# A change to a kernel

A Trainium2 kernel in Tile for eight cores. Each change is traced through the code before it is run; then its result is given, and at the end why.

## The inputs

From the reference program:

~~~python
kernel_name = 'mk_flamingo_gated_d1_seqx_r4_5e74d6'
~~~

The reference program's inputs, by name, type and shape, before any split over the cores:

~~~text
x: bfloat16 [4, 512, 512]
ctx_2048: bfloat16 [4, 512, 512]
g_xattn: bfloat16 [1]
g_ffn: bfloat16 [1]
L0_xattn_w: bfloat16 [512]
L0_xattn_u: bfloat16 [512]
L0_ffn_ln1_w: bfloat16 [512]
L0_ffn_ln2_w: bfloat16 [512]
L0_ffn_Wq: bfloat16 [512, 512]
L0_ffn_Wk: bfloat16 [512, 512]
L0_ffn_Wv: bfloat16 [512, 512]
L0_ffn_Wo: bfloat16 [512, 512]
L0_ffn_A: bfloat16 [512, 16]
L0_ffn_B: bfloat16 [16, 2048]
L0_ffn_W_in_base: bfloat16 [2048, 512]
L0_ffn_W_up_base: bfloat16 [2048, 512]
L0_ffn_W_down: bfloat16 [512, 2048]
~~~

## The kernel

This version passes the check below. Lines that stand in the diff are not repeated here, as marked.

~~~python
import math
from contextlib import ExitStack
import concourse.bass as bass
import concourse.tile as tile
from concourse import mybir
from concourse.libnrt import (
    PhysicalAddress,
    get_dma_mask_from_physical,
    logical_to_physical_core_id,
)
from concourse.masks import make_identity
BF = mybir.dt.bfloat16
F32 = mybir.dt.float32
ACTF = mybir.ActivationFunctionType
ALU = mybir.AluOpType
AX = mybir.AxisListType
POOL = mybir.EngineType.Pool
PAIR_AXES = ("core_a", "core_b")
# ... lines 19 to 38 stand in the diff
    return logical_to_physical_core_id(base + rank, arm.node_id_4, trn_type="TRN2")
def _send(tc, cc, plan, after=None):
    for arm in tc.SwitchCoreId([POOL]):
        me = arm.logical % 8
# ... lines 43 to 52 stand in the diff
            pa = PhysicalAddress.from_phys(dst_phys)
            transfers.append(
                bass.RemoteDMATransfer(
                    dma_engine_mask=mask,
                    srcs=[src],
                    dsts=[bass.Dst(dst, rid=pa.rid, pnc=pa.pnc, write_sem=sem.sem)],
                    alu_op=bass.HOSTGEN_ALU_COPY,
                )
            )
        if transfers:
            cc.remote_dma_fused(transfers)
        if after is not None:
            after(me)
def kernel(tc, ins, outs):
    nc = tc.nc
    out = outs[0]
    V, S, G, T = nc.vector, nc.scalar, nc.gpsimd, nc.tensor
    with ExitStack() as es:
        big = es.enter_context(tc.sbuf_pool(name="big", bufs=1))
        wk = es.enter_context(tc.sbuf_pool(name="wk", bufs=2))
        ps = es.enter_context(tc.psum_pool(name="ps", bufs=2))
# ... lines 74 to 116 stand in the diff
        ident = bt([128, 128], BF, "ident")
        G.memset(ident[:], 0.0)
        G.affine_select(out=ident[:], in_=ident[:], pattern=[[-1, 128]], compare_op=ALU.not_equal,
                        fill=1.0, base=0, channel_multiplier=1)
        epsb = bt([128, 1], F32, "epsb")
# ... lines 122 to 189 stand in the diff
            V.bn_stats(st[:, t], x_sb[:, t])
            V.bn_aggr(mv[:, t], st[:, t])
# ... lines 192 to 236 stand in the diff
                for j in range(4):
# ... lines 238 to 264 stand in the diff
            return wk.tile([128, 512], F32, name=name, tag="f32", bufs=12)
        def w_scan(ct):
            o = o_t[ct]
            V.tensor_tensor_scan(o[:, 1:513], vt[:, ct:ct + 1].to_broadcast([128, 512]), kT[:, ct], NEG, ALU.add, ALU.max)
            g = f32t("g")
            V.scalar_tensor_tensor(g[:], o[:, 0:512], vt[:, ct:ct + 1], kT[:, ct], ALU.add, ALU.subtract)
            W[ct]["g"] = g
        def w_a2(ct):
            d = W[ct]
            m2, m1 = f32t("m2"), f32t("m1")
            V.tensor_scalar(m2[:], d["g"][:], 0.0, None, ALU.max)
            V.tensor_scalar(m1[:], d["g"][:], 0.0, None, ALU.min)
            d["e2"], d["a2"] = f32t("e2"), f32t("a2_")
            S.activation(d["e2"][:], m2[:], ACTF.Exp, scale=-1.0)
            S.activation(d["a2"][:], m1[:], ACTF.Exp)
            d["ev2"] = f32t("ev2")
            G.tensor_tensor(d["ev2"][:], d["e2"][:], vT[:, ct], ALU.mult)
# ... lines 282 to 302 stand in the diff
            d["rd"] = f32t("rd")
            S.activation(d["rd"][:], ln[:], ACTF.Exp, scale=-1.0)
# ... lines 305 to 313 stand in the diff
            y = wk.tile([128, 512], BF, name="y")
            V.tensor_tensor(y[:], d["dn"][:, 1], d["rd"][:], ALU.mult)
            V.tensor_tensor(x1o[:, ct], y[:], xT[:, ct], ALU.add)
        def w_send(ct):
            sem = (sem_x0, sem_x1)[ct]
            def plan(me):
# ... lines 320 to 373 stand in the diff
        lv = f32t("lv")
        S.activation(lv[:], var[:], ACTF.Ln)
        sc = f32t("sc")
        S.activation(sc[:], lv[:], ACTF.Exp, scale=-0.5)
        scb = bt([128, 512], BF, "scb")
        S.activation(scb[:], lv[:], ACTF.Exp, scale=-0.5)
        xc = [bt([128, 2, 512], BF, f"xc{i}") for i in range(2)]
        xh_t = [bt([128, 2, 512], BF, f"xh{i}") for i in range(2)]
        def xh(dk):
            return xh_t[dk % 2][:, dk // 2]
        for ct in range(2):
            V.tensor_tensor(xc[ct][:], x1r[ct][:], mu[:].unsqueeze(1).to_broadcast([128, 2, 512]), ALU.subtract)
        qT = [bt([128, 512], BF, f"qT{g}") for g in range(2)]
        kTt = [bt([128, 512], BF, f"kT{g}") for g in range(2)]
        V.tensor_tensor(qT[0][:], qk0[:, 0], sc[:], ALU.mult)
        V.tensor_tensor(kTt[0][:], qk0[:, 1], sc[:], ALU.mult)
        for ct in range(2):
            V.tensor_tensor(xh_t[ct][:], xc[ct][:], scb[:].unsqueeze(1).to_broadcast([128, 2, 512]), ALU.mult)
        lr = f32t("lr")
# ... lines 393 to 399 stand in the diff
        zo = bt([128, 4, 256], BF, "zo")
        ST_OFF = {0: 0, 1: 512, 3: 896, 2: 1024}
        pTs = [None] * 4
        mxs = [None] * 4
# ... lines 404 to 413 stand in the diff
                    r = slice(32 * j, 32 * j + 32)
                    T.matmul(p[:, a, c0:c0 + n], lhsT=qT[g][r, qt * 128:(qt + 1) * 128], rhs=kTt[g][r, 0:n],
                             start=(c0 == 0), stop=False)
# ... lines 417 to 423 stand in the diff
                V.tensor_reduce(mm[hg][:, qt, col:col + 33:32], p[:, :, c0:c0 + n], axis=AX.X, op=ALU.max, negate=True)
        def max_t(hg):
            g, js = heads(hg)
            r = slice(32 * js[0], 32 * js[0] + 64)
            p = px([128, 512], BF, "mp")
            for qt in range(4):
                T.transpose(p[:, qt * 128:(qt + 1) * 128], mm[hg][:, qt], ident[:])
# ... lines 431 to 441 stand in the diff
                tot += n
                for a, j in enumerate(js):
                    r = slice(32 * j, 32 * j + 32)
                    T.matmul(p[:, a, c0:c0 + n], lhsT=kTt[g][r, kt * 128:(kt + 1) * 128], rhs=qT[g][r, kt * 128:512],
                             start=(c0 == 0), stop=False)
                for a, j in enumerate(js):
                    r = slice(32 * j, 32 * j + 32)
                    T.matmul(p[:, a, c0:c0 + n], lhsT=sel[r, :], rhs=mxs[hg][r, kt * 128:512],
                             start=False, stop=False)
# ... lines 451 to 458 stand in the diff
            g, js = heads(hg)
            pT = pTs[hg]
            p = px([128, 2, 4, 17], F32, "pvp")
            for a, j in enumerate(js):
                h = 4 * g + j
                for qt in range(4):
                    for kt in range(qt + 1):
                        c0 = ST_OFF[kt] + (qt - kt) * 128
                        T.matmul(p[:, a, qt], lhsT=pT[:, a, c0:c0 + 128], rhs=vaug[:, kt, h], start=(kt == 0), stop=(kt == qt))
            return p
        def pv_norm(hg, p):
            rl = wk.tile([128, 2, 4], F32, name="rl")
            V.reciprocal(rl[:], p[:, :, :, 16])
            att = wk.tile([128, 2, 4, 16], F32, name="att")
            V.tensor_tensor(att[:], p[:, :, :, 0:16], rl[:].unsqueeze(3).to_broadcast([128, 2, 4, 16]), ALU.mult)
            t = acc[hg % 2]
            if hg == 0:
                V.tensor_tensor(t[:], att[:, 0], att[:, 1], ALU.add)
            else:
# ... lines 478 to 506 stand in the diff
            for hh in range(2):
                zz = wk.tile([128, 512], BF, name="zz")
# ... lines 509 to 557 stand in the diff
            b, h = me // 2, me % 2
            return [(2 * b + e, at_r[:, h], at_s[:], sem_at, 8) for e in range(2)]
# ... lines 560 to 575 stand in the diff
        V.tensor_copy(mod[:, :, :, 0:16], mod1[:].unsqueeze(2).to_broadcast([128, 4, 4, 16]))
        p = px([128, 512], BF, "pmt")
        for t in range(4):
# ... lines 579 to 610 stand in the diff
        def send_part(i):
            S.activation(part[i][:], dps[i][:], ACTF.Copy)
            sem = (sem_p0, sem_p1)[i]
            def plan(me):
                return [(me ^ 1, pr[i][:], part[i][:], sem, 8)]
            _send(tc, cc, plan)
            cc.wait_inc(sem, 8, acquire=[pr[i][:]])
# ... lines 618 to 648 stand in the diff
~~~

## The check

Each version is built for the chip and then run in the instruction-level simulator with its race detector on. The run must end, and the outputs must be finite and agree with the reference within bounds. A version can fail by a data race, a semaphore race, a deadlock, NaN or inf, wrong values, a read of memory that it has not written, or a refusal by the build. The simulator fills memory that was never written with NaN and refuses most reads of bytes that still belong to an earlier tile. Tile gives a tile its slot at its first write; tiles of one tag take their slots in the order in which the code first writes them, while other ready work may be reordered; a deadlock over slots is found when the kernel is built.

## Change 1, to the kernel above

~~~diff
--- before.py
+++ after.py
@@ -19,20 +19,22 @@
 NEG = -1e38
 LN_EPS = 1e-5
 RMS_EPS = 1e-6
+SLICE_AXES = ("hbm", "core_a", "core_b")
 def input_shard_spec():
     return {
         "x": (PAIR_AXES, None, None),
         "ctx_2048": (PAIR_AXES, None, "hbm"),
         "L0_xattn_w": ("hbm",),
         "L0_xattn_u": ("hbm",),
-        "L0_ffn_Wq": ("hbm", None),
-        "L0_ffn_Wk": ("hbm", None),
-        "L0_ffn_Wv": ("hbm", None),
+        "L0_ffn_ln1_w": (PAIR_AXES,),
+        "L0_ffn_Wq": ("hbm", PAIR_AXES),
+        "L0_ffn_Wk": ("hbm", PAIR_AXES),
+        "L0_ffn_Wv": ("hbm", PAIR_AXES),
         "L0_ffn_Wo": (None, "hbm"),
-        "L0_ffn_B": (None, "hbm"),
-        "L0_ffn_W_in_base": ("hbm", None),
-        "L0_ffn_W_up_base": ("hbm", None),
-        "L0_ffn_W_down": (None, "hbm"),
+        "L0_ffn_B": (None, SLICE_AXES),
+        "L0_ffn_W_in_base": (SLICE_AXES, None),
+        "L0_ffn_W_up_base": (SLICE_AXES, None),
+        "L0_ffn_W_down": (None, SLICE_AXES),
     }
 def _phys(arm, rank):
     base = arm.logical - arm.logical % 8
@@ -43,10 +45,16 @@
         src_phys = _phys(arm, me)
         taken = 0
         transfers = []
+        todo = []
         for dst_rank, dst, src, sem, count in plan(me):
             dst_phys = _phys(arm, dst_rank)
-            free = get_dma_mask_from_physical(src_phys, dst_phys) & ~taken
-            pick = [e for e in range(16) if free >> e & 1][:count]
+            todo.append((get_dma_mask_from_physical(src_phys, dst_phys), dst_phys, dst, src, sem, count))
+        narrow = 0xFFFF
+        for t in todo:
+            narrow &= t[0]
+        for allowed, dst_phys, dst, src, sem, count in sorted(todo, key=lambda t: bin(t[0]).count("1")):
+            free = [e for e in range(16) if (allowed & ~taken) >> e & 1]
+            pick = sorted(free, key=lambda e: (narrow >> e & 1, e))[:count]
             assert len(pick) == count
             mask = sum(1 << e for e in pick)
             taken |= mask
@@ -74,43 +82,50 @@
         es.enter_context(tc.manual_schedule())
         def bt(shape, dt, name):
             return big.tile(shape, dt, name=name, tag=name)
-        def pa(shape, dt, name):
-            return ps.tile(shape, dt, name=name, tag="A", bufs=3)
+        def pS(shape, dt, name):
+            return ps.tile(shape, dt, name=name, tag="S", bufs=1)
+        def pT_(shape, dt, name):
+            return ps.tile(shape, dt, name=name, tag="T", bufs=1)
+        def pF(shape, dt, name):
+            return ps.tile(shape, dt, name=name, tag="F", bufs=2)
         def px(shape, dt, name):
             return ps.tile(shape, dt, name=name, tag="x", bufs=2)
+        S.preload_act_table_set("exp_and_others")
         x_sb = bt([128, 4, 512], BF, "x_sb")
         xo_sb = bt([128, 4, 256], BF, "xo_sb")
         c_sb = bt([128, 4, 256], BF, "c_sb")
-        vec = bt([12, 128], BF, "vec")
+        vec = bt([9, 128], BF, "vec")
         gx = bt([128, 2], BF, "gx")
         wo_n = bt([128, 4, 256], BF, "wo_n")
         a_n = bt([128, 4, 16], BF, "a_n")
-        wq_n = bt([128, 2, 512], BF, "wq_n")
-        wk_n = bt([128, 2, 512], BF, "wk_n")
-        wv_n = bt([128, 2, 512], BF, "wv_n")
-        win_n = bt([128, 8, 512], BF, "win_n")
-        wup_n = bt([128, 8, 512], BF, "wup_n")
-        wd_n = bt([128, 4, 1024], BF, "wd_n")
-        b4 = bt([128, 1024], BF, "b4")
+        wq_n = bt([128, 2, 128], BF, "wq_n")
+        wk_n = bt([128, 2, 128], BF, "wk_n")
+        wv_n = bt([128, 2, 128], BF, "wv_n")
+        win_n = bt([128, 2, 512], BF, "win_n")
+        wup_n = bt([128, 2, 512], BF, "wup_n")
+        wd_n = bt([128, 4, 256], BF, "wd_n")
         xr = ins["x"][0].rearrange("(t p) c -> p t c", p=128)
         for t in range(4):
             nc.sync.dma_start(out=x_sb[:, t], in_=xr[:, t])
+        nc.scalar.dma_start(out=c_sb[:], in_=ins["ctx_2048"][0].rearrange("(t p) c -> p t c", p=128))
         nc.scalar.dma_start(out=gx[:, 0:1], in_=ins["g_xattn"][:].unsqueeze(0).to_broadcast([128, 1]))
-        nc.scalar.dma_start(out=gx[:, 1:2], in_=ins["g_ffn"][:].unsqueeze(0).to_broadcast([128, 1]))
-        nc.scalar.dma_start(out=c_sb[:], in_=ins["ctx_2048"][0].rearrange("(t p) c -> p t c", p=128))
+        nc.scalar.dma_start(out=vec[0:2], in_=ins["L0_xattn_w"].rearrange("(t p) -> t p", p=128))
+        nc.scalar.dma_start(out=vec[2:4], in_=ins["L0_xattn_u"].rearrange("(t p) -> t p", p=128))
         pid = nc.sync.partition_id()
         half = nc.sync.snap(pid % 2)
         hoff = nc.sync.snap(half * 256)
         nc.sync.dma_start(out=xo_sb[:], in_=xr[:, :, bass.ds(hoff, 256)])
-        nc.scalar.dma_start(out=vec[0:2], in_=ins["L0_xattn_w"].rearrange("(t p) -> t p", p=128))
-        nc.scalar.dma_start(out=vec[2:4], in_=ins["L0_xattn_u"].rearrange("(t p) -> t p", p=128))
-        nc.scalar.dma_start(out=vec[4:8], in_=ins["L0_ffn_ln1_w"].rearrange("(t p) -> t p", p=128))
-        nc.scalar.dma_start(out=vec[8:12], in_=ins["L0_ffn_ln2_w"].rearrange("(t p) -> t p", p=128))
         nc.sync.dma_start(out=wq_n[:], in_=ins["L0_ffn_Wq"].rearrange("(t p) f -> p t f", p=128))
         nc.sync.dma_start(out=wk_n[:], in_=ins["L0_ffn_Wk"].rearrange("(t p) f -> p t f", p=128))
+        nc.sync.dma_start(out=vec[4:5], in_=ins["L0_ffn_ln1_w"].rearrange("(t p) -> t p", p=128))
+        nc.sync.dma_start(out=vec[5:9], in_=ins["L0_ffn_ln2_w"].rearrange("(t p) -> t p", p=128))
+        nc.sync.dma_start(out=gx[:, 1:2], in_=ins["g_ffn"][:].unsqueeze(0).to_broadcast([128, 1]))
         nc.sync.dma_start(out=a_n[:], in_=ins["L0_ffn_A"].rearrange("(t p) f -> p t f", p=128))
         nc.sync.dma_start(out=wo_n[:], in_=ins["L0_ffn_Wo"].rearrange("(t p) f -> p t f", p=128))
         nc.sync.dma_start(out=wv_n[:], in_=ins["L0_ffn_Wv"].rearrange("(t p) f -> p t f", p=128))
+        nc.sync.dma_start(out=wup_n[:], in_=ins["L0_ffn_W_up_base"].rearrange("(t p) f -> p t f", p=128))
+        nc.sync.dma_start(out=win_n[:], in_=ins["L0_ffn_W_in_base"].rearrange("(t p) f -> p t f", p=128))
+        nc.sync.dma_start(out=wd_n[:], in_=ins["L0_ffn_W_down"].rearrange("(t p) f -> p t f", p=128))
         dpid = nc.vector.partition_id()
         dhalf = nc.vector.snap(dpid % 2)
         offs_half = [nc.vector.snap((1 - dhalf) * 256), nc.vector.snap(dhalf * 256)]
@@ -122,68 +137,70 @@
         V.memset(epsb[:], LN_EPS)
         ones = bt([128, 128], BF, "ones")
         V.memset(ones[:], 1.0 / 512.0)
+        o_t = [bt([128, 516], F32, f"o{i}") for i in range(2)]
+        pq_t = [bt([128, 2, 514], BF, f"pq{i}") for i in range(2)]
+        for i in range(2):
+            V.memset(o_t[i][:, 0:1], NEG)
+            V.memset(pq_t[i][:, :, 0:1], 0.0)
         hm = bt([128, 4], F32, "hm")
         G.memset(hm[:], 1.0)
         G.affine_select(out=hm[:], in_=hm[:], pattern=[[-32, 4]], compare_op=ALU.is_ge,
                         fill=0.0, base=0, channel_multiplier=1)
         G.affine_select(out=hm[:], in_=hm[:], pattern=[[32, 4]], compare_op=ALU.is_ge,
                         fill=0.0, base=31, channel_multiplier=-1)
-        o_t = [bt([128, 516], F32, f"o{i}") for i in range(2)]
-        pq_t = [bt([128, 2, 514], BF, f"pq{i}") for i in range(2)]
-        for i in range(2):
-            V.memset(o_t[i][:, 0:1], NEG)
-            V.memset(pq_t[i][:, :, 0:1], 0.0)
-        mm = [bt([128, 4, 128], BF, f"mm{g}") for g in range(4)]
-        for g in range(4):
-            V.memset(mm[g][:].bitcast(F32), 0.0)
-        sel = bt([128, 128], BF, "sel")
-        V.memset(sel[:], 0.0)
-        for j in range(4):
-            V.memset(sel[32 * j:32 * j + 1], 1.0)
-        vaug = bt([128, 4, 8, 17], BF, "vaug")
-        V.memset(vaug[:, :, :, 16:17], 1.0)
-        b_4 = b4
-        V.memset(b_4[:].bitcast(F32), 0.0)
+        wB = bt([128, 4, 2304], BF, "wB")
+        wC = bt([128, 4, 2, 512], BF, "wC")
+        wA = bt([128, 4, 656], BF, "wA")
+        wAo = bt([128, 640], BF, "wAo")
+        G.memset(wB[:, 0, 2048:2304].bitcast(F32), 0.0)
+        for i in range(4):
+            nc.sync.dma_start(out=wB[32 * i:32 * i + 16, 0, 2048:2304], in_=ins["L0_ffn_B"][:, :])
         x1r = [bt([128, 2, 512], BF, f"x1r{i}") for i in range(2)]
         at_r = bt([128, 2, 64], F32, "at_r")
         pr = [bt([128, 512], BF, f"pr{i}") for i in range(2)]
         fin = [bt([128, 8, 512], BF, f"fin{i}") for i in range(2)]
-        for i in range(2):
-            G.memset(fin[i][:].bitcast(F32), 0.0)
-        mq = bt([128, 128], BF, "mq")
-        G.memset(mq[:], 0.0)
-        G.affine_select(out=mq[:], in_=mq[:], pattern=[[-1, 128]], compare_op=ALU.is_ge,
-                        fill=-1e30, base=0, channel_multiplier=1)
-        mk = bt([128, 128], BF, "mk")
-        G.memset(mk[:], 0.0)
-        G.affine_select(out=mk[:], in_=mk[:], pattern=[[1, 128]], compare_op=ALU.is_ge,
-                        fill=-1e30, base=0, channel_multiplier=-1)
-        for i in range(4):
-            nc.sync.dma_start(out=b4[32 * i:32 * i + 16, :], in_=ins["L0_ffn_B"][:, :])
-        nc.sync.dma_start(out=wup_n[:], in_=ins["L0_ffn_W_up_base"].rearrange("(t p) f -> p t f", p=128))
-        nc.sync.dma_start(out=win_n[:], in_=ins["L0_ffn_W_in_base"].rearrange("(t p) f -> p t f", p=128))
-        nc.sync.dma_start(out=wd_n[:], in_=ins["L0_ffn_W_down"].rearrange("(t p) f -> p t f", p=128))
         cc = es.enter_context(
             tc.collective(
                 replica_groups=[list(range(8))],
-                shared_outs=[x1r[0][:], x1r[1][:], at_r[:], pr[0][:], pr[1][:], fin[0][:], fin[1][:]],
-                sems=7,
+                shared_outs=[wA[:], wB[:], wC[:], x1r[0][:], x1r[1][:], at_r[:], pr[0][:], pr[1][:],
+                             fin[0][:], fin[1][:]],
+                sems=10,
             )
         )
-        sem_x0, sem_x1, sem_at, sem_p0, sem_p1, sem_f0, sem_f1 = cc.sems
+        sem_a, sem_b, sem_c, sem_x0, sem_x1, sem_at, sem_p0, sem_p1, sem_f0, sem_f1 = cc.sems
+        mm = [bt([128, 4, 128], BF, f"mm{g}") for g in range(4)]
+        sel = bt([128, 128], BF, "sel")
+        vaug = bt([128, 4, 8, 17], BF, "vaug")
+        mod = bt([128, 4, 4, 32], BF, "mod")
+        mq = bt([128, 128], BF, "mq")
+        mk = bt([128, 128], BF, "mk")
+        def consts1():
+            G.memset(mq[:], 0.0)
+            G.affine_select(out=mq[:], in_=mq[:], pattern=[[-1, 128]], compare_op=ALU.is_ge,
+                            fill=-1e30, base=0, channel_multiplier=1)
+            G.memset(mk[:], 0.0)
+            G.affine_select(out=mk[:], in_=mk[:], pattern=[[1, 128]], compare_op=ALU.is_ge,
+                            fill=-1e30, base=0, channel_multiplier=-1)
+            G.memset(sel[:], 0.0)
+            for j in range(4):
+                G.memset(sel[32 * j:32 * j + 1], 1.0)
+            G.memset(vaug[:, :, :, 16:17], 1.0)
+            for g in range(4):
+                G.memset(mm[g][:].bitcast(F32), 0.0)
+            G.memset(mod[:].bitcast(F32), 0.0)
         tg = bt([128, 2], F32, "tg")
         S.activation(tg[:], gx[:], ACTF.Tanh)
         S.preload_act_table_set("natural_log_exp_and_others")
-        def tr_to(src, name, alloc):
-            p = alloc([128, 2, 512], BF, name)
-            for ct in range(2):
+        def tr_to(src, name, alloc, cts=(0, 1), p=None):
+            if p is None:
+                p = alloc([128, 2, 512], BF, name)
+            for ct in cts:
                 for t in range(4):
                     T.transpose(p[:, ct, t * 128:(t + 1) * 128], src[:, t, ct * 128:(ct + 1) * 128], ident[:])
             return p
         vT = bt([128, 2, 512], BF, "vT")
         xT = bt([128, 2, 512], BF, "xT")
         pc = tr_to(c_sb, "pc", px)
-        S.activation(vT[:], pc[:], ACTF.Copy, scale=tg[:, 0:1])
         st = bt([128, 4, 6], F32, "st")
         mv = bt([128, 4, 2], F32, "mv")
         for t in range(4):
@@ -192,45 +209,32 @@
         r1 = bt([128, 4], F32, "r1")
         S.activation(r1[:], mv[:, :, 1], ACTF.Ln, bias=epsb[:])
         S.activation(r1[:], r1[:], ACTF.Exp, scale=-0.5)
+        S.activation(vT[:], pc[:], ACTF.Copy, scale=tg[:, 0:1])
         vps = px([128, 16], BF, "vps")
-        T.transpose(vps[:, 0:12], vec[:], ident[0:12, 0:12])
-        vt = bt([128, 12], F32, "vt")
-        V.tensor_copy(vt[:], vps[:, 0:12])
+        T.transpose(vps[:, 0:9], vec[:], ident[0:9, 0:9])
+        ktok = bt([128, 4, 256], BF, "ktok")
+        for ct in range(2):
+            for t in range(4):
+                cs = slice(128 * ct, 128 * ct + 128)
+                V.tensor_scalar(ktok[:, t, cs], xo_sb[:, t, cs], mv[:, t, 0:1], r1[:, t:t + 1], ALU.subtract, ALU.mult)
+            if ct == 0:
+                vt = bt([128, 9], F32, "vt")
+                V.tensor_copy(vt[:], vps[:, 0:9])
+        kT = tr_to(ktok, "pk", pF, (0,))
+        tr_to(ktok, "pk", pF, (1,), kT)
+        cpos = bt([128, 2], F32, "cpos")
         cneg = bt([128, 2], F32, "cneg")
-        V.scalar_tensor_tensor(cneg[:], vt[:, 0:2], -1.0, vt[:, 2:4], ALU.mult, ALU.subtract)
-        l1s = bt([128, 4], F32, "l1s")
-        V.tensor_scalar(l1s[:], vt[:, 4:8], 32.0 ** -0.25, None, ALU.mult)
-        ktok = bt([128, 4, 256], BF, "ktok")
-        for t in range(4):
-            V.tensor_scalar(ktok[:, t], xo_sb[:, t], mv[:, t, 0:1], r1[:, t:t + 1], ALU.subtract, ALU.mult)
-        kT = tr_to(ktok, "pk", pa)
+        l1s = bt([128, 1], F32, "l1s")
         pxx = tr_to(xo_sb, "pxx", px)
         S.activation(xT[:], pxx[:], ACTF.Copy)
-        winT = bt([128, 4, 1024], BF, "winT")
-        wupT = bt([128, 4, 1024], BF, "wupT")
-        wdT = bt([128, 8, 512], BF, "wdT")
-        wqk = bt([128, 4, 512], BF, "wqk")
-        wvp = bt([128, 4, 144], BF, "wvp")
         mbd = bt([128, 2, 4, 16], BF, "mbd")
-        def prep_qk(i):
-            p = px([128, 2, 512], BF, "pw1")
-            for n in range(2):
-                dk = 2 * i + n
-                for t in range(2):
-                    T.transpose(p[:, n, t * 128:(t + 1) * 128], wq_n[:, t, dk * 128:(dk + 1) * 128], ident[:])
-                    T.transpose(p[:, n, 256 + t * 128:256 + (t + 1) * 128], wk_n[:, t, dk * 128:(dk + 1) * 128], ident[:])
-            for n in range(2):
-                dk = 2 * i + n
-                S.activation(wqk[:, dk], p[:, n], ACTF.Copy, scale=l1s[:, dk:dk + 1])
-        cm = bt([128, 512], BF, "cm")
-        def prep_center():
-            p = px([128, 512], F32, "pcm")
-            for dk in range(4):
-                T.matmul(p[:], lhsT=ones[:], rhs=wqk[:, dk], start=(dk == 0), stop=(dk == 3))
-            S.activation(cm[:], p[:], ACTF.Copy)
-        def prep_center2(dks):
-            for dk in dks:
-                G.tensor_tensor(wqk[:, dk], wqk[:, dk], cm[:], ALU.subtract)
+        cmn = bt([128, 512], BF, "cmn")
+        def prep_qk():
+            p = px([128, 512], BF, "pw1")
+            for t in range(2):
+                T.transpose(p[:, t * 128:(t + 1) * 128], wq_n[:, t], ident[:])
+                T.transpose(p[:, 256 + t * 128:256 + (t + 1) * 128], wk_n[:, t], ident[:])
+            S.activation(wAo[:, 0:512], p[:], ACTF.Copy, scale=l1s[:])
         def prep_v1():
             p = px([128, 2, 16], F32, "pm")
             for i in range(2):
@@ -238,27 +242,42 @@
                     T.matmul(p[:, i], lhsT=wo_n[:, j, i * 128:(i + 1) * 128], rhs=a_n[:, j], start=(j == 0), stop=(j == 3))
             V.tensor_tensor(mbd[:], p[:].unsqueeze(2).to_broadcast([128, 2, 4, 16]),
                             hm[:].unsqueeze(1).unsqueeze(3).to_broadcast([128, 2, 4, 16]), ALU.mult)
-            V.tensor_tensor(wvp[:, :, 128:144], a_n[:], vt[:, 8:12].unsqueeze(2).to_broadcast([128, 4, 16]), ALU.mult)
         def prep_v2():
-            p = px([128, 4, 128], F32, "pv_")
-            for dk in range(4):
-                for i in range(2):
-                    T.matmul(p[:, dk, i * 64:(i + 1) * 64], lhsT=wv_n[:, i, dk * 128:(dk + 1) * 128],
-                             rhs=mbd[:, i].rearrange("p a b -> p (a b)"), start=True, stop=True)
-            for dk in range(4):
-                S.activation(wvp[:, dk, 0:128], p[:, dk], ACTF.Copy, scale=vt[:, 4 + dk:5 + dk])
-        def prep_ffn(src, dst, dk):
-            p = px([128, 8, 128], BF, "pw2")
-            for t in range(8):
-                T.transpose(p[:, t], src[:, t, dk * 128:(dk + 1) * 128], ident[:])
-            S.activation(dst[:, dk], p[:].rearrange("p a b -> p (a b)"), ACTF.Copy, scale=vt[:, 8 + dk:9 + dk])
-        def prep_wd(f4):
-            p = pa([128, 4, 512], BF, "pw3")
-            for j in range(4):
+            p = px([128, 128], F32, "pv_")
+            for i in range(2):
+                T.matmul(p[:, i * 64:(i + 1) * 64], lhsT=wv_n[:, i], rhs=mbd[:, i].rearrange("p a b -> p (a b)"),
+                         start=True, stop=True)
+            S.activation(wAo[:, 512:640], p[:], ACTF.Copy, scale=vt[:, 4:5])
+        def prep_in(i):
+            p = px([128, 2, 512], BF, "pw2")
+            for n in range(2):
+                dk = 2 * i + n
+                for t in range(2):
+                    T.transpose(p[:, n, t * 128:(t + 1) * 128], wup_n[:, t, dk * 128:(dk + 1) * 128], ident[:])
+                    T.transpose(p[:, n, 256 + t * 128:256 + (t + 1) * 128], win_n[:, t, dk * 128:(dk + 1) * 128], ident[:])
+            for n in range(2):
+                dk = 2 * i + n
+                S.activation(wB[:, 0, dk * 512:(dk + 1) * 512], p[:, n], ACTF.Copy, scale=vt[:, 5 + dk:6 + dk])
+        def prep_wd():
+            p = px([128, 2, 512], BF, "pw3")
+            for j in range(2):
                 for dk in range(4):
-                    ft = 4 * f4 + j
-                    T.transpose(p[:, j, dk * 128:(dk + 1) * 128], wd_n[:, dk, ft * 128:(ft + 1) * 128], ident[:])
-            S.activation(wdT[:, 4 * f4:4 * f4 + 4], p[:], ACTF.Copy, scale=tg[:, 1:2])
+                    T.transpose(p[:, j, dk * 128:(dk + 1) * 128], wd_n[:, dk, j * 128:(j + 1) * 128], ident[:])
+            S.activation(wC[:, 0], p[:], ACTF.Copy, scale=tg[:, 1:2])
+        def send_wA():
+            def plan(me):
+                b, h = me // 2, me % 2
+                return [(2 * c + h, wA[:, b, 0:640], wAo[:], sem_a, 4) for c in range(4)]
+            _send(tc, cc, plan)
+        def send_w(tile, sem):
+            def plan(me):
+                b, h = me // 2, me % 2
+                return [(2 * (b ^ s) + h, tile[:, s], tile[:, 0], sem, 8 if s == 1 else 4) for s in range(1, 4)]
+            _send(tc, cc, plan)
+        def warm(n):
+            p = px([128, 512], F32, "warm")
+            for _ in range(n):
+                T.matmul(p[:], lhsT=ident[:], rhs=vT[:, 0], start=True, stop=True)
         x1o = bt([128, 2, 512], BF, "x1o")
         W = [dict() for _ in range(2)]
         def f32t(name):
@@ -282,21 +301,26 @@
         def w_ae(ct):
             d = W[ct]
             mE, mA = f32t("mE"), f32t("mA")
-            V.tensor_scalar(mE[:], d["g"][:], cneg[:, ct:ct + 1], 0.0, ALU.add, ALU.max)
-            V.tensor_scalar(mA[:], d["g"][:], cneg[:, ct:ct + 1], 0.0, ALU.add, ALU.min)
+            S.activation(mE[:], d["g"][:], ACTF.Relu, bias=cneg[:, ct:ct + 1])
             d["e"] = wk.tile([128, 512], BF, name="e")
             d["a"] = wk.tile([128, 512], BF, name="a")
             S.activation(d["e"][:], mE[:], ACTF.Exp, scale=-1.0)
-            S.activation(d["a"][:], mA[:], ACTF.Exp)
+            S.activation(mA[:], d["g"][:], ACTF.Relu, scale=-1.0, bias=cpos[:, ct:ct + 1])
+            S.activation(d["a"][:], mA[:], ACTF.Exp, scale=-1.0)
             d["ev"] = wk.tile([128, 512], BF, name="ev")
             G.tensor_tensor(d["ev"][:], d["e"][:], vT[:, ct], ALU.mult)
+            d["dn"] = (pS, pT_)[ct]([128, 2, 512], F32, "dn")
+            T.matmul(d["dn"][:, 0], lhsT=ident[:], rhs=d["e"][:], start=True, stop=False)
+        def w_ae2(ct):
+            d = W[ct]
+            T.matmul(d["dn"][:, 1], lhsT=ident[:], rhs=d["ev"][:], start=True, stop=False)
         def w_q(ct):
             d = W[ct]
             V.tensor_tensor_scan(pq_t[ct][:, 1, 1:513], d["a2"][:], d["e2"][:], 0.0, ALU.mult, ALU.add)
+        def w_q2(ct):
+            d = W[ct]
             d["aq"] = wk.tile([128, 512], BF, name="aq")
             V.tensor_tensor(d["aq"][:], pq_t[ct][:, 1, 0:512], d["a"][:], ALU.mult)
-            d["dn"] = pa([128, 2, 512], F32, "dn")
-            T.matmul(d["dn"][:, 0], lhsT=ident[:], rhs=d["e"][:], start=True, stop=False)
             T.matmul(d["dn"][:, 0], lhsT=ident[:], rhs=d["aq"][:], start=False, stop=True)
             ln = f32t("ln")
             S.activation(ln[:], d["dn"][:, 0], ACTF.Ln)
@@ -305,9 +329,10 @@
         def w_p(ct):
             d = W[ct]
             V.tensor_tensor_scan(pq_t[ct][:, 0, 1:513], d["a2"][:], d["ev2"][:], 0.0, ALU.mult, ALU.add)
+        def w_p2(ct):
+            d = W[ct]
             d["ap"] = wk.tile([128, 512], BF, name="ap")
             V.tensor_tensor(d["ap"][:], pq_t[ct][:, 0, 0:512], d["a"][:], ALU.mult)
-            T.matmul(d["dn"][:, 1], lhsT=ident[:], rhs=d["ev"][:], start=True, stop=False)
             T.matmul(d["dn"][:, 1], lhsT=ident[:], rhs=d["ap"][:], start=False, stop=True)
         def w_y(ct):
             d = W[ct]
@@ -320,54 +345,77 @@
                 b, h = me // 2, me % 2
                 return [(2 * b + e, x1r[ct][:, h], x1o[:, ct], sem, 8) for e in range(2)]
             _send(tc, cc, plan)
-            cc.wait_inc(sem, 16, acquire=[x1r[ct][:]])
         w_scan(0)
+        V.scalar_tensor_tensor(cneg[:], vt[:, 0:2], -1.0, vt[:, 2:4], ALU.mult, ALU.subtract)
+        V.tensor_tensor(cpos[:], vt[:, 0:2], vt[:, 2:4], ALU.add)
+        V.tensor_scalar(l1s[:], vt[:, 4:5], 32.0 ** -0.25, None, ALU.mult)
+        prep_qk()
         w_a2(0)
+        prep_v1()
+        w_scan(1)
         w_ae(0)
-        prep_qk(0)
-        w_scan(1)
+        prep_v2()
+        send_wA()
         w_q(0)
         w_a2(1)
-        prep_qk(1)
+        prep_in(0)
+        w_q2(0)
+        w_ae2(0)
         w_p(0)
         w_ae(1)
-        prep_center()
+        prep_in(1)
+        send_w(wB, sem_b)
+        w_p2(0)
+        w_q(1)
         w_y(0)
         w_send(0)
-        prep_v1()
-        w_q(1)
-        prep_center2(range(4))
-        prep_v2()
+        w_q2(1)
+        w_ae2(1)
+        prep_wd()
         w_p(1)
-        prep_ffn(wup_n, wupT, 0)
+        send_w(wC, sem_c)
+        cc.wait_inc(sem_a, 16, acquire=[wA[:]])
+        pcm = px([128, 512], F32, "pcm")
+        for dk in range(4):
+            T.matmul(pcm[:], lhsT=ones[:], rhs=wA[:, dk, 0:512], start=(dk == 0), stop=(dk == 3))
+        S.activation(cmn[:], pcm[:], ACTF.Copy, scale=-4.0)
+        w_p2(1)
         w_y(1)
+        consts1()
+        cc.wait_inc(sem_x0, 16, acquire=[x1r[0][:]])
         w_send(1)
-        for dk in range(1, 4):
-            prep_ffn(wup_n, wupT, dk)
+        G.tensor_tensor(wA[:, :, 640:656], a_n[:], vt[:, 5:9].unsqueeze(2).to_broadcast([128, 4, 16]), ALU.mult)
+        cc.wait_inc(sem_x1, 16, acquire=[x1r[1][:]])
+        cc.wait_inc(sem_b, 16, acquire=[wB[:]])
+        cc.wait_inc(sem_c, 16, acquire=[wC[:]])
         order = [0, 2, 1, 3]
         def x1(dk):
             return x1r[dk % 2][:, dk // 2]
         sq = [bt([128, 2, 512], BF, f"sq{i}") for i in range(2)]
-        me_p = pa([128, 2, 512], F32, "me_p")
-        qk0 = pa([128, 2, 512], F32, "qk0")
-        qk1 = [px([128, 512], F32, f"qk1{i}") for i in range(2)]
+        me_p = pS([128, 2, 512], F32, "me_p")
+        qk0 = pT_([128, 2, 512], F32, "qk0")
+        qk1 = [pF([128, 512], F32, f"qk1{i}") for i in range(2)]
+        qk_dst = ((0, qk0[:, 0]), (256, qk0[:, 1]), (128, qk1[0][:]), (384, qk1[1][:]))
+        mu = bt([128, 512], BF, "mu")
+        musq = f32t("musq")
         for ct in range(2):
             V.tensor_tensor(sq[ct][:], x1r[ct][:], x1r[ct][:], ALU.mult)
             for hh in range(2):
-                first, last = ct == 0 and hh == 0, ct == 1 and hh == 1
-                T.matmul(me_p[:, 0], lhsT=ones[:], rhs=x1r[ct][:, hh], start=first, stop=last)
-            for hh in range(2):
-                first, last = ct == 0 and hh == 0, ct == 1 and hh == 1
-                T.matmul(me_p[:, 1], lhsT=ones[:], rhs=sq[ct][:, hh], start=first, stop=last)
-            for c0, dst in ((0, qk0[:, 0]), (256, qk0[:, 1]), (128, qk1[0][:]), (384, qk1[1][:])):
+                T.matmul(me_p[:, 0], lhsT=ones[:], rhs=x1r[ct][:, hh], start=ct == 0 and hh == 0, stop=ct == 1 and hh == 1)
+            for n, (c0, dst) in enumerate(qk_dst):
                 for hh in range(2):
-                    first, last = ct == 0 and hh == 0, ct == 1 and hh == 1
                     dk = 2 * hh + ct
-                    T.matmul(dst, lhsT=wqk[:, dk, c0:c0 + 128], rhs=x1(dk), start=first, stop=last)
-        mu = bt([128, 512], BF, "mu")
-        musq = f32t("musq")
+                    T.matmul(dst, lhsT=wA[:, dk, c0:c0 + 128], rhs=x1(dk), start=ct == 0 and hh == 0, stop=False)
+                if n == 0:
+                    for hh in range(2):
+                        T.matmul(me_p[:, 1], lhsT=ones[:], rhs=sq[ct][:, hh], start=ct == 0 and hh == 0,
+                                 stop=ct == 1 and hh == 1)
+            if ct == 0:
+                warm(8)
+        S.activation(mu[:], me_p[:, 0], ACTF.Copy)
         S.activation(musq[:], me_p[:, 0], ACTF.Square, scale=math.sqrt(1.0 + RMS_EPS))
-        S.activation(mu[:], me_p[:, 0], ACTF.Copy)
+        for c0, dst in qk_dst:
+            T.matmul(dst, lhsT=cmn[:, c0:c0 + 128], rhs=mu[:], start=False, stop=True)
         var = f32t("var")
         V.scalar_tensor_tensor(var[:], me_p[:, 1], 1.0 + RMS_EPS, musq[:], ALU.mult, ALU.subtract)
         V.tensor_scalar(var[:], var[:], 0.0, LN_EPS * RMS_EPS, ALU.max, ALU.add)
@@ -393,7 +441,7 @@
         S.activation(lr[:], var[:], ACTF.Ln, bias=epsb[:], scale=1.0 / (1.0 + RMS_EPS))
         rs = bt([128, 512], BF, "rs")
         S.activation(rs[:], lr[:], ACTF.Exp, scale=-0.5)
-        up = big.tile([128, 8, 512], BF, name="up", tag="wup_n")
+        up = big.tile([128, 8, 512], BF, name="up")
         gb = big.tile([128, 8, 512], BF, name="gb")
         hA = bt([128, 4, 16], F32, "hA")
         z = big.tile([128, 4, 512], BF, name="z", tag="x_sb")
@@ -404,10 +452,10 @@
         def heads(hg):
             g, jj = hg // 2, hg % 2
             return g, [2 * jj, 2 * jj + 1]
-        def s_chunk(hg, c):
+        def s_chunk(hg, c, alloc=pS):
             g, js = heads(hg)
             parts = (((3, 0),), ((2, 0), (0, 384)), ((1, 0),))[c]
-            p = pa([128, 2, 512], F32, "sp")
+            p = alloc([128, 2, 512], F32, "sp")
             for qt, c0 in parts:
                 n = (qt + 1) * 128
                 for a, j in enumerate(js):
@@ -417,7 +465,8 @@
             for qt, c0 in parts:
                 n = (qt + 1) * 128
                 for a in range(2):
-                    T.matmul(p[:, a, c0 + n - 128:c0 + n], lhsT=ident[:], rhs=mq[:], start=False, stop=(qt, c0) == parts[-1])
+                    T.matmul(p[:, a, c0 + n - 128:c0 + n], lhsT=ident[:], rhs=mq[:], start=False,
+                             stop=(qt, c0) == parts[-1])
             for qt, c0 in parts:
                 n = (qt + 1) * 128
                 col = 32 * js[0]
@@ -431,11 +480,11 @@
             mxs[hg] = wk.tile([128, 512], BF, name="mx")
             S.activation(mxs[hg][r], p[r], ACTF.Copy)
             pTs[hg] = wk.tile([128, 2, 1280], BF, name="pT")
-        def st_chunk(hg, c):
+        def st_chunk(hg, c, alloc=pT_):
             g, js = heads(hg)
             parts = (((0, 0),), ((1, 0), (3, 384)), ((2, 0),))[c]
             base = (0, 512, 1024)[c]
-            p = pa([128, 2, 512], F32, "stp")
+            p = alloc([128, 2, 512], F32, "stp")
             tot = 0
             for kt, c0 in parts:
                 n = 512 - 128 * kt
@@ -451,8 +500,7 @@
             for kt, c0 in parts:
                 for a in range(2):
                     T.matmul(p[:, a, c0:c0 + 128], lhsT=ident[:], rhs=mk[:], start=False, stop=(kt, c0) == parts[-1])
-            pT = pTs[hg]
-            S.activation(pT[:, :, base:base + tot], p[:, :, 0:tot], ACTF.Exp)
+            S.activation(pTs[hg][:, :, base:base + tot], p[:, :, 0:tot], ACTF.Exp)
         acc = [bt([128, 4, 16], F32, f"acc{i}") for i in range(2)]
         at_s = bt([128, 64], F32, "at_s")
         def pv_mm(hg):
@@ -478,29 +526,36 @@
                 V.tensor_tensor(t[:], att[:, 0], acc[(hg - 1) % 2][:], ALU.add)
                 dst = at_s[:].rearrange("p (t r) -> p t r", r=16) if hg == 3 else t[:]
                 V.tensor_tensor(dst, t[:], att[:, 1], ALU.add)
-        def ffn_in(wT, dst, i, eng):
-            p = pa([128, 2, 512], F32, "pf")
-            for n in range(2):
-                ft = 2 * i + n
-                for m, dk in enumerate(order):
-                    T.matmul(p[:, n], lhsT=wT[:, dk, ft * 128:(ft + 1) * 128], rhs=xh(dk), start=(m == 0), stop=(m == 3))
+        def ffn_in(which, dst, ft, eng):
+            p = pF([128, 512], F32, "pf")
+            s, n = ft // 2, ft % 2
+            for m, dk in enumerate(order):
+                c0 = dk * 512 + which * 256 + n * 128
+                T.matmul(p[:], lhsT=wB[:, s, c0:c0 + 128], rhs=xh(dk), start=(m == 0), stop=(m == 3))
             if eng is S:
-                S.activation(dst[:, 2 * i:2 * i + 2], p[:], ACTF.Copy)
+                S.activation(dst[:, ft], p[:], ACTF.Copy)
             else:
-                V.tensor_copy(dst[:, 2 * i:2 * i + 2], p[:])
+                V.tensor_copy(dst[:, ft], p[:])
+        def U(ft, eng):
+            ffn_in(0, up, ft, eng)
+        def GB(ft, eng):
+            ffn_in(1, gb, ft, eng)
         def v_part(i):
             p = px([128, 2, 144], F32, "pvv")
             for n in range(2):
                 t = 2 * i + n
                 for m, dk in enumerate(order):
-                    T.matmul(p[:, n], lhsT=xh(dk)[:, t * 128:(t + 1) * 128], rhs=wvp[:, dk], start=(m == 0), stop=(m == 3))
-            V.tensor_copy(vaug[:, 2 * i:2 * i + 2, :, 0:16], p[:, :, 0:128].rearrange("p t (h r) -> p t h r", r=16))
-            V.tensor_copy(hA[:, 2 * i:2 * i + 2], p[:, :, 128:144])
+                    T.matmul(p[:, n], lhsT=xh(dk)[:, t * 128:(t + 1) * 128], rhs=wA[:, dk, 512:656], start=(m == 0), stop=(m == 3))
+            S.activation(vaug[:, 2 * i:2 * i + 2, :, 0:16], p[:, :, 0:128].rearrange("p t (h r) -> p t h r", r=16), ACTF.Copy)
+            S.activation(hA[:, 2 * i:2 * i + 2], p[:, :, 128:144], ACTF.Copy)
         s_chunk(0, 0)
-        s_chunk(0, 1)
-        prep_ffn_late = [(win_n, winT, dk) for dk in range(4)]
+        v_part(0)
+        v_part(1)
         V.tensor_tensor(qT[1][:], qk1[0][:], sc[:], ALU.mult)
         V.tensor_tensor(kTt[1][:], qk1[1][:], sc[:], ALU.mult)
+        s_chunk(0, 1, pT_)
+        U(0, S)
+        s_chunk(0, 2)
         rsg = bt([128, 512], BF, "rsg")
         V.tensor_scalar(rsg[:], rs[:], tg[:, 1:2], None, ALU.mult)
         for ct in range(2):
@@ -509,49 +564,50 @@
                 G.tensor_tensor(zz[:], xc[ct][:, hh], rsg[:], ALU.mult)
                 G.tensor_tensor(z[:, 2 * hh + ct], zz[:], x1r[ct][:, hh], ALU.add)
         nc.sync.dma_start(out=zo[:], in_=z[:, :, bass.ds(hoff, 256)])
-        s_chunk(0, 2)
-        v_part(0)
-        v_part(1)
-        ffn_in(wupT, up, 0, S)
-        s_chunk(1, 0)
+        U(1, S)
+        s_chunk(1, 0, pT_)
+        U(2, S)
         max_t(0)
-        prep_ffn(win_n, winT, 0)
+        s_chunk(1, 1)
         st_chunk(0, 0)
-        s_chunk(1, 1)
+        U(3, V)
+        s_chunk(1, 2)
         st_chunk(0, 1)
-        s_chunk(1, 2)
-        ffn_in(wupT, up, 1, S)
-        st_chunk(0, 2)
+        U(4, S)
         s_chunk(2, 0)
         max_t(1)
+        st_chunk(0, 2)
+        U(5, V)
+        s_chunk(2, 1)
+        st_chunk(1, 0)
         p0 = pv_mm(0)
-        st_chunk(1, 0)
+        U(6, S)
+        s_chunk(2, 2)
         pv_norm(0, p0)
-        s_chunk(2, 1)
         st_chunk(1, 1)
-        ffn_in(wupT, up, 2, S)
-        s_chunk(2, 2)
+        U(7, V)
+        s_chunk(3, 0)
+        max_t(2)
         st_chunk(1, 2)
-        s_chunk(3, 0)
-        prep_ffn(win_n, winT, 1)
-        max_t(2)
+        GB(0, S)
+        s_chunk(3, 1)
+        st_chunk(2, 0)
         p1 = pv_mm(1)
-        st_chunk(2, 0)
+        GB(1, V)
+        s_chunk(3, 2)
         pv_norm(1, p1)
-        s_chunk(3, 1)
         st_chunk(2, 1)
-        ffn_in(wupT, up, 3, S)
-        s_chunk(3, 2)
-        st_chunk(2, 2)
-        prep_ffn(win_n, winT, 2)
+        GB(2, S)
         max_t(3)
+        st_chunk(2, 2, pS)
+        GB(3, V)
+        st_chunk(3, 0)
         p2 = pv_mm(2)
-        st_chunk(3, 0)
+        st_chunk(3, 1, pS)
         pv_norm(2, p2)
-        st_chunk(3, 1)
-        prep_ffn(win_n, winT, 3)
+        GB(4, V)
         st_chunk(3, 2)
-        ffn_in(winT, gb, 0, V)
+        GB(5, V)
         p3 = pv_mm(3)
         pv_norm(3, p3)
         def plan_at(me):
@@ -560,16 +616,12 @@
         _send(tc, cc, plan_at)
         cc.wait_inc(sem_at, 16, acquire=[at_r[:]])
         S.preload_act_table_set("silu_and_others")
-        ffn_in(winT, gb, 1, S)
-        ffn_in(winT, gb, 2, V)
-        ffn_in(winT, gb, 3, S)
-        prep_wd(0)
-        prep_wd(1)
+        GB(6, S)
+        GB(7, V)
+        warm(6)
         asum = bt([128, 64], F32, "asum")
         V.tensor_tensor(asum[:], at_r[:, 0], at_r[:, 1], ALU.add)
         S.activation(asum[:], asum[:], ACTF.Tanh)
-        mod = bt([128, 4, 4, 32], BF, "mod")
-        V.memset(mod[:].bitcast(F32), 0.0)
         mod1 = bt([128, 4, 16], BF, "mod1")
         V.scalar_tensor_tensor(mod1[:].rearrange("p t r -> p (t r)"), asum[:], 0.1,
                                hA[:].rearrange("p t r -> p (t r)"), ALU.mult, ALU.mult)
@@ -579,32 +631,31 @@
             T.transpose(p[:, t * 128:(t + 1) * 128], mod[:, t].rearrange("p a b -> p (a b)"), ident[:])
         mT = bt([128, 512], BF, "mT")
         V.tensor_copy(mT[:], p[:])
-        gu = big.tile([128, 8, 512], BF, name="gu", tag="win_n")
-        def gate(i):
-            p = pa([128, 2, 512], F32, "pg")
+        gu = bt([128, 8, 512], BF, "gu")
+        def gate(i, alloc):
+            p = alloc([128, 2, 512], F32, "pg")
             for n in range(2):
                 T.matmul(p[:, n], lhsT=ident[:], rhs=gb[:, 2 * i + n], start=True, stop=False)
             for n in range(2):
-                ft = 2 * i + n
-                r = slice(32 * (ft % 4), 32 * (ft % 4) + 32)
-                T.matmul(p[:, n], lhsT=b4[r, ft * 128:(ft + 1) * 128], rhs=mT[r, :], start=False, stop=True)
-            sg = wk.tile([128, 2, 512], BF, name="sg", tag="f32", bufs=12)
+                r = slice(64 * (i % 2) + 32 * n, 64 * (i % 2) + 32 * n + 32)
+                T.matmul(p[:, n], lhsT=wB[r, i, 2048 + n * 128:2048 + (n + 1) * 128], rhs=mT[r, :], start=False, stop=True)
+            sg = wk.tile([128, 2, 512], BF, name="sg")
             S.activation(sg[:], p[:], ACTF.Silu)
             for hh in range(2):
                 V.tensor_tensor(gu[:, 2 * i:2 * i + 2, bass.ds(offs_half[hh], 256)], sg[:, :, 256 * hh:256 * hh + 256],
                                 up[:, 2 * i:2 * i + 2, 256 * hh:256 * hh + 256], ALU.mult)
         dps = {}
         def down(slot, fts):
+            own = slot >= 2
             if slot not in dps:
-                dps[slot] = px([128, 512], F32, "po")
-            own = slot >= 2
+                dps[slot] = (pF if slot % 2 else px)([128, 512], F32, "po")
+                if own:
+                    for dk in range(4):
+                        T.matmul(dps[slot][:, dk * 128:(dk + 1) * 128], lhsT=zo[:, dk, (slot - 2) * 128:(slot - 1) * 128],
+                                 rhs=ident[:], start=(dk == 0), stop=False)
             p = dps[slot]
-            if own and fts[0] == 0:
-                for dk in range(4):
-                    T.matmul(p[:, dk * 128:(dk + 1) * 128], lhsT=zo[:, dk, (slot - 2) * 128:(slot - 1) * 128],
-                             rhs=ident[:], start=(dk == 0), stop=False)
             for ft in fts:
-                T.matmul(p[:], lhsT=gu[:, ft, slot * 128:(slot + 1) * 128], rhs=wdT[:, ft],
+                T.matmul(p[:], lhsT=gu[:, ft, slot * 128:(slot + 1) * 128], rhs=wC[:, ft // 2, ft % 2],
                          start=(not own and ft == 0), stop=(ft == 7))
         part = [bt([128, 512], BF, f"part{i}") for i in range(2)]
         fo = [bt([128, 512], BF, f"fo{i}") for i in range(2)]
@@ -618,31 +669,36 @@
         def send_fin(i):
             V.tensor_tensor(fo[i][:], dps[2 + i][:], pr[i][:], ALU.add)
             def plan(me):
-                return [(0, fin[i][:, me], fo[i][:], (sem_f0, sem_f1)[i], 8)]
+                return [(0, fin[i][:, me], fo[i][:], (sem_f0, sem_f1)[i], 8)] if me else []
             _send(tc, cc, plan)
         def wait_fin(i):
             def after(me):
                 if me == 0:
-                    cc.wait_inc((sem_f0, sem_f1)[i], 64, acquire=[fin[i][:]])
+                    cc.wait_inc((sem_f0, sem_f1)[i], 56, acquire=[fin[i][:]])
             _send(tc, cc, lambda me: [], after)
-        gate(0)
-        gate(1)
+        orr = out[:, :, :].flatten().rearrange("(r t p f) -> p r t f", r=8, t=2, p=128)
+        def store(i):
+            with tc.If(pid == 0):
+                nc.sync.dma_start(out=orr[:, 0, i], in_=fo[i][:])
+                nc.sync.dma_start(out=orr[:, 1:8, i], in_=fin[i][:, 1:8])
+        gate(0, pS)
+        gate(1, pT_)
         down(0, [0, 1])
-        gate(2)
+        gate(2, pS)
         down(0, [2, 3])
-        gate(3)
-        down(0, [4, 5, 6, 7])
+        down(2, [0, 1])
+        gate(3, pT_)
+        down(2, [2, 3])
+        down(0, [4, 5])
+        down(0, [6, 7])
         send_part(0)
-        down(2, list(range(8)))
+        down(2, [4, 5, 6, 7])
         send_fin(0)
         down(1, list(range(8)))
         send_part(1)
+        wait_fin(0)
         down(3, list(range(8)))
         send_fin(1)
-        wait_fin(0)
-        orr = out[:, :, :].flatten().rearrange("(r t p f) -> p r t f", r=8, t=2, p=128)
-        for k in range(2):
-            (nc.sync if k else nc.scalar).dma_start(out=orr[:, 4 * k:4 * k + 4, 0], in_=fin[0][:, 4 * k:4 * k + 4])
+        store(0)
         wait_fin(1)
-        for k in range(2):
-            (nc.sync if k else nc.scalar).dma_start(out=orr[:, 4 * k:4 * k + 4, 1], in_=fin[1][:, 4 * k:4 * k + 4])
+        store(1)
~~~

### Trace

1. Hunks in order.
   - Shard spec: Wq/Wk/Wv cut to 256x128; B, W_in, W_up and W_down cut to 256-wide slices.
   - `_send`: new engine pick.
   - PSUM tags: `A` replaced by `S`, `T`, `F`; loads reordered and shrunk.
   - `wA`/`wB`/`wC`/`wAo` are new, with `sem_a`, `sem_b`, `sem_c`. The constants move to Pool in `consts1`.
   - Weight prep now works per slice, followed by sends. Mean-centring becomes a rank-one matmul with `cmn`.
   - `w_*` stages are split and reordered; the attention/FFN order changes.
   - `up`, `gu` and `sg` get their own tags.
   - `fin` count goes from 64 to 56; the store sits under `tc.If(pid == 0)`.

2. PSUM space. `S` is [128,2,512] F32, two banks, bufs 1. `T` is the same. `F` is one bank x 2 (`pk` is BF, 2 KiB). `x` is one bank x 2. 2+2+2+2 = 8 banks, exactly full.

3. SBUF.
   - Removed: winT, wupT, wdT 24576; wqk 4096; wvp 1152; b4 2048; shrink of win/wup/wd 18432; shrink of wq/wk/wv 4608. Together 54912.
   - Added: wB 18432, wC 8192, wA 5248, wAo 1280, `up` 8192, `gu` 8192, `sg` 2x2048. Together 53632.
   - The total shrinks.

4. Is the `vec` layout consistent? Rows 0:2 are w, 2:4 u, 4 ln1, 5:9 ln2. Readers use `vt[:, 4:5]` and `vt[:, 5 + dk:6 + dk]` (5..8). The transpose now has 9 two-byte columns, an odd count. The Trainium skill's PSUM page says such a transpose zeroes the half-word after the last element. That is column 9 of a 16-wide tile, and `V.tensor_copy(vt[:], vps[:, 0:9])` never reads it.

5. Do the `wA` exchange counts match? Core (b,h) sends four transfers of 4 engines to `2 * c + h`, itself included. Each core receives from four cores of its h: 4x4 = 16, matching `cc.wait_inc(sem_a, 16`. Destination `wA[:, b, 0:640]` and `wAo` [128,640] agree. `wAo` is filled in 0:512 by `prep_qk` and in 512:640 by `prep_v2`, both before `send_wA()`. Columns 640:656 come from `G.tensor_tensor(wA[:, :, 640:656]` after the acquire and before `v_part`.

6. `wB`/`wC`: s=1 carries 8, s=2 and s=3 carry 4 each; the receive total is 16. Slot s on core b holds slice b^s. Is the permuted order harmful? `up`, `gb`, B and `wC` all use `ft // 2` as slot, and `down` sums over ft, so the permutation cancels. `prep_in` puts up at 0:256 and in at 256:512; `c0 = dk * 512 + which * 256 + n * 128` agrees.

7. Does a local write to slot 0 race with remote writes? Remote writes go to `tile[:, s]`, s = 1..3. Local writes go to `wB[:, 0, ...]` and `wC[:, 0]`, so the bytes are disjoint. The B rows' memset and DMAs stand before `tc.collective`, and the activations before their send.

8. `assert len(pick) == count`: the four transfers need all 16 engines. The masks from `get_dma_mask_from_physical` are not printed. The narrowest transfer picks first, and each pick takes the engines common to all last. This stays open, and a failure there would be a build refusal.

9. Pool order: send wA, wB, x0, wC; wait a; consts; wait x0; send x1; waits x1, b, c. Could a wait precede a send that some peer needs? All of wA, wB, x0 and wC leave before the first wait, and x1 leaves before wait x1. No cycle.

10. Gate maths. Old `a` = exp(min(g+cneg,0)). New `mA` = relu(-g+cpos) with cpos = w+u = -cneg, then exp(-mA): equal. `mE` is likewise equal.

11. Centring. `pcm` is the column mean of wqk and `cmn` is -4 times it. Both `cmn` and `mu` are equal on all 128 partitions, so the matmul adds 128 * (-4) * cm * mu = -512 cm mu, which is the old subtraction. The groups run with `stop=False` until that last matmul. `qk0`'s halves sit in separate banks and each `qk1` has its own, so no `start` clears another group.

12. `f32` slots, 12 bufs, in write order: g0, m2, m1, e2, a2, ev2, g1, mE0, mA0, then m2, m1, e2 of ct 1. The 13th (a2_1) needs a freed slot; g0 is last read in `w_ae(0)`, earlier in code. The 15th and 16th (ln0, rd0) need freed slots too; e2_0 is last read by `w_q(0)`, earlier in code. So do the 17th and 18th (mE1, mA1); a2_0 and ev2_0 are last read by `w_p(0)`, which stands before `w_ae(1)`. So does the 19th (ln1); g1 is last read in `w_ae(1)`. The last, lr, comes after `w_p(1)`, where a2_1 is last read. No waiting cycle.

13. PSUM slots.
    - `dn` 0 in `S` ends at `w_y(0)`; `dn` 1 in `T` ends at `w_y(1)`. `me_p` and `qk0` come later.
    - `kT` holds one `F` slot until `w_scan(1)`. `qk1` takes both and is freed by the `qT[1]`/`kTt[1]` products, before `U(0)`.
    - `p0`..`p3` hold one `x` slot each and are normalised before the next `pv_mm`; `max_t` fits in the other.
    - At the end, dps 0 and 2 are `x`; 1 and 3 are `F`.

14. Attention order. Each `max_t(hg)` follows all three `s_chunk(hg, *)`. `max_t(2)` reuses the `mx` of hg 0 after `st_chunk(0, 2)`; `max_t(3)` comes after `st_chunk(1, 2)`. The `pT` of hg 2 is first written after `pv_mm(0)`, that of hg 3 after `pv_mm(1)`. `mm`, `sel`, `vaug`, `mq`, `mk` and `mod` are memset in `consts1`, ahead of every reader.

15. `gate` rows: r = 64*(i%2)+32n picks one of four copies of B; rows 16..31 of each copy were memset to zero, and `mod` is zero there too. Legal and complete.

16. The `fin` memset is gone. Who reads unwritten `fin`? Rank 0 sends nothing to itself; seven senders x 8 = 56. The store reads `fin[i][:, 1:8]` and `fo[i]`, and only under `tc.If(pid == 0)`. Other cores leave `out` unwritten; before, they stored memset zeros, so those copies were not being compared for values.

17. Tail order on rank 0's Pool: `send_part(1)` precedes `wait_fin(0)`, so partner 1 is not starved. `send_fin(1)` follows a wait that needs only `send_fin(0)` from the others, so it ends.

18. Weighing. No certain fault was found. The riskiest new access is the peers' write into `wB` beside the local slot 0; the disjoint `tile[:, s]` and `cc.wait_inc(sem_b, 16, acquire=[wB[:]])` close it. What remains is the unseen engine masks and the unwritten `out` on seven cores. The forecast is a pass.

Verdict before the run: it passes the check (chance of passing: 75 in 100).

### Result

The version passed the check.

## Why change 1 passed

A near version read memory that it had not written, or went out of bounds:

~~~text
concourse.bass_interp.WorkerFailure: Worker process crashed during simulation: 1 (exit code 1), 2 (exit code 1), 3 (exit code 1), 4 (exit code 1), 5 (exit code 1), 6 (exit code 1), 7 (exit code 1), 8 (exit code 1)
Worker 1 raised RuntimeError: Attempt to read data for sbuf tensor l1s_244 (id: 57) accessed memory that's uninitialized
(The other workers' errors are in this exception's `raised`, and on stderr.)
~~~

From that version to this one:

~~~diff
--- before.py
+++ after.py
@@ -347,8 +347,8 @@
             _send(tc, cc, plan)
         w_scan(0)
-        prep_qk()
         V.scalar_tensor_tensor(cneg[:], vt[:, 0:2], -1.0, vt[:, 2:4], ALU.mult, ALU.subtract)
         V.tensor_tensor(cpos[:], vt[:, 0:2], vt[:, 2:4], ALU.add)
         V.tensor_scalar(l1s[:], vt[:, 4:5], 32.0 ** -0.25, None, ALU.mult)
+        prep_qk()
         w_a2(0)
         prep_v1()
~~~

`prep_qk()` ends with `S.activation(wAo[:, 0:512], p[:], ACTF.Copy, scale=l1s[:])`, so `l1s` must be written before that call in code order. The only writer is `V.tensor_scalar(l1s[:], vt[:, 4:5], 32.0 ** -0.25, None, ALU.mult)`. Change 1 moved this writer, together with `cneg`, from ahead of all weight preparation to just after `w_scan(0)`. It still stands one line above `prep_qk()`, and `vt` is copied earlier still, in the `ktok` loop, so the write is traced first and the activation depends on it.

In the near version `prep_qk()` stood before the `cneg`, `cpos` and `l1s` lines. The activation was then traced with no earlier write to depend on, and the run stopped: "Attempt to read data for sbuf tensor l1s_244 (id: 57) accessed memory that's uninitialized". The only line that differs is the place of that call.

The deciding rule comes from the code and the message: a dependency follows traced program order, so a reader traced before its writer does not wait for it. The same order covers `cneg` and `cpos`, which `w_ae(0)` reads later. In the kernel before the change, `l1s` was computed before `prep_qk(0)`, which kept it safe there.

On a chip. No chip run of this version is shown, and a pass in the simulator leaves that open.

The trace in hindsight. The forecast was right, but no step checked that `l1s`, `cneg` and `cpos` are written ahead of their readers; step 10 took up only the values of `cneg` and `cpos`. Step 5 called `wAo` filled by `prep_qk` without asking who writes its scale, and step 4 looked only at `vt`. The pass was reached without the place the near version broke.

Step 12's count holds on a recount: twelve tiles come first, so a2_1 is the 13th. The totals in step 3 hold too: 54912 and 53632. Step 9's "waits" on Pool are false: by default `cc.wait_inc` executes nothing and holds no engine; later accesses to the `acquire=` buffers wait. Step 17 leans on the same idea.

The pass settles the engine masks left open in step 8 and the unwritten `out` on other cores.

To carry over. When a change moves the computation of small per-partition operands such as `l1s` into the middle of a reordered sequence, check that each helper reading them as scale or bias is called after the line that writes them.
